# A change to a kernel

A Trainium2 kernel in raw Bass for eight cores. Each change is traced through the code before it is run; then its result is given, and at the end why.

## The inputs

From the reference program:

~~~python
kernel_name = 'mk_prb_d1_jaxref_1024_0112c8'
def setup_inputs(seed: int = 0):
    np.random.seed(seed)
    _w = jnp.asarray
    def _L0_attn_setup():
        import jax, jax.numpy as jnp
        import numpy as np
        B, T = (4, 2048)
        D_MODEL = 1024
        N_HEADS = 8
        HEAD_DIM = 256
        KV_LRANK = 64
        def _orthogonalize_per_head(w):
            chunks = w.reshape(N_HEADS, HEAD_DIM, D_MODEL)
            def ns(m):
                A = m @ m.T
                Bm = 1.5 * jnp.eye(HEAD_DIM, dtype=m.dtype) - 0.5 * A
                return Bm @ m
            return jax.vmap(ns)(chunks).reshape(w.shape)
        key = jax.random.key(seed)
        ks = jax.random.split(key, 6)
        def lin(k, out_dim, in_dim):
            bound = 1.0 / np.sqrt(in_dim)
            return jax.random.uniform(k, (out_dim, in_dim), jnp.float32, -bound, bound)
        Wq = _orthogonalize_per_head(lin(ks[0], N_HEADS * HEAD_DIM, D_MODEL))
        return {'x': jax.random.normal(ks[1], (B, T, D_MODEL), jnp.float32), 'Wq': Wq, 'Wkv_down': lin(ks[2], KV_LRANK, D_MODEL), 'Wk_up': lin(ks[3], N_HEADS * HEAD_DIM, KV_LRANK), 'Wv_up': lin(ks[4], N_HEADS * HEAD_DIM, KV_LRANK), 'Wo': lin(ks[5], D_MODEL, N_HEADS * HEAD_DIM)}
    _L0_attn_in = _L0_attn_setup()
    def _L0_ffn_setup():
        import jax, jax.numpy as jnp
        import numpy as np
        BLOCK = 16
        _GRID = jnp.array([0.0, 0.5, 1.0, 1.5, 2.0, 3.0, 4.0, 6.0], dtype=jnp.float32)
        _MID = jnp.array([0.25, 0.75, 1.25, 1.75, 2.5, 3.5, 5.0], dtype=jnp.float32)
        def fp4_quant_dequant(x):
            shape = x.shape
            xb = x.reshape(shape[:-1] + (shape[-1] // BLOCK, BLOCK))
            scale = jnp.max(jnp.abs(xb), axis=-1, keepdims=True) / 6.0
            scale = jnp.maximum(scale, jnp.float32(1e-12))
            xn = xb / scale
            idx = jnp.searchsorted(_MID, jnp.abs(xn))
            q = _GRID[idx] * jnp.sign(xn) * scale
            return q.reshape(shape)
        def fp4_linear(x, w):
            xq = fp4_quant_dequant(x)
            wq = fp4_quant_dequant(w)
            return jnp.einsum('bsk,nk->bsn', xq, wq)
        key = jax.random.key(seed)
        k1, k2, k3, k4 = jax.random.split(key, 4)
        H, I = (1024, 2816)
        x = jax.random.normal(k1, (4, 4096, H), dtype=jnp.float32)
        w_gate = jax.random.normal(k2, (I, H), dtype=jnp.float32) * 0.02
        w_up = jax.random.normal(k3, (I, H), dtype=jnp.float32) * 0.02
        w_down = jax.random.normal(k4, (H, I), dtype=jnp.float32) * 0.02
        return {'x': x, 'w_gate': w_gate, 'w_up': w_up, 'w_down': w_down}
    _L0_ffn_in = _L0_ffn_setup()
    _d = {
        "L0_attn_x": _L0_attn_in["x"],
        "L0_attn_Wq": _L0_attn_in["Wq"],
        "L0_attn_Wkv_down": _L0_attn_in["Wkv_down"],
        "L0_attn_Wk_up": _L0_attn_in["Wk_up"],
        "L0_attn_Wv_up": _L0_attn_in["Wv_up"],
        "L0_attn_Wo": _L0_attn_in["Wo"],
        "L0_ffn_w_gate": _L0_ffn_in["w_gate"],
        "L0_ffn_w_up": _L0_ffn_in["w_up"],
        "L0_ffn_w_down": _L0_ffn_in["w_down"],
    }
    _x0 = _d["L0_attn_x"]
    _d["L0_attn_x"] = jax.random.normal(jax.random.fold_in(jax.random.key(seed), 1), (4, 4096, 1024), dtype=_x0.dtype)
    del _x0
    return _d
~~~

## The kernel

This version passes the check below. Parts that the changes do not touch are left out, as marked.

~~~python
import numpy as np
import contextlib
import concourse.bass as bass
import concourse.mybir as mybir
from concourse.bass_utils import run_bass_kernel_spmd
F32 = mybir.dt.float32
BF16 = mybir.dt.bfloat16
AF = mybir.ActivationFunctionType
ALU = mybir.AluOpType
AX = mybir.AxisListType
D = 1024
TC = 2048
TB = 4096
NH, HD = 8, 256
DQ = NH * HD
LR = 64
IF = 2816
KC = D // 128
SCALE = 1.0 / 16.0
BOUND2 = (SCALE * 1.02) ** 2
GRID = 2.0 ** 19
SIX = 6.0 * GRID
KADD = 12.5 * 2.0 ** 38
SHRINK = 1.0 - 2.0 ** -22
HCH = [(0, 512), (512, 512), (1024, 512), (1536, 512), (2048, 512), (2560, 256)]
HGR = [(0, 1024), (1024, 1024), (2048, 768)]
ORD = [0, 2, 1, 3, 4, 5, 6, 7, 8, 9, 10, 11, 12, 13, 14, 15]
VO_AT = {4: 0, 5: 1, 6: 2, 7: 3}
LOADS = [("x", 0), ("x", 1), ("x", 2), ("x", 3), ("w", 0), ("w", 1), ("x", 4), ("x", 5), ("w", 2), ("w", 3),
         ("x", 6), ("x", 7), ("w", 4), ("w", 5), ("w", 6), ("w", 7)] + [("x", p) for p in range(8, 16)]
LOAD_OF = {v: m for m, v in enumerate(LOADS)}
JOBS = """T0 T1 K0 T2 T3 K1 W0 Q00 Q01 T4 T5 K2 Q02 W1 Q10 Q11 Q12 T6 T7 K3 Q03 Q13 W2 Q20 Q21 Q22 T8 Q23 W3 T9
          Q30 T10 K4 Q31 T11 Q32 T12 K5 Q33 T13 T14 K6 K7 T15 K8""".split()
KCH = [(512 * c, 512) for c in range(7)] + [(3584, 256), (3840, 256)]
KBANK = [6, 7, 6, 7, 6, 7, 6, 7, 7]
KLAST = [0, 1, 2, 3, 4, 5, 6, 8]
QGROUPS = [["Q00"], ["Q01"], ["Q02", "Q10"], ["Q11"], ["Q12", "Q03"], ["Q13", "Q20"], ["Q21"], ["Q22"],
           ["Q23", "Q30"], ["Q31"], ["Q32"], ["Q33"]]
QGROUP_OF = {q: g for g, qs in enumerate(QGROUPS) for q in qs}
UNITS = [("x", t, 0, D) for t in ORD[:2]]
KA = len(UNITS)
UNITS += [("g", i, 0, D) for i in range(22)] + [("u", i, 0, D) for i in range(22)]
K_GU = len(UNITS)
K_D = K_GU
UNITS += [("d", i, c0, cl) for i in range(8) for c0, cl in HGR]
KF = len(UNITS)
for _i in range(16):
    if _i >= 1 and _i + 1 < 16:
        UNITS.append(("x", ORD[_i + 1], 0, D))
    UNITS += [("h", _i, c0, cl) for c0, cl in HGR]
NU = len(UNITS)
UNIT_OF = {u[:3]: k for k, u in enumerate(UNITS)}
EARLY = UNIT_OF[("h", 1, 0)]
EVENTS = [(it, c) for it in range(16) for c in range(32)]
NE = len(EVENTS)
def mains_before(job):
    return sum({"K": 1, "Q": 1, "W": 2}.get(b[0], 0) for b in JOBS[:JOBS.index(job)])
def norms_before(job):
    return sum(1 for b in JOBS[:JOBS.index(job)] if b[0] in "KQ")
def norms_of(job):
    return norms_before(job) + 1
def att_units(it):
    n = KF - KA
    return range(KA + n * it // 16, KA + n * (it + 1) // 16)
def loads_before(k):
    return sum(1 for m in range(k % 3, k, 3) if m >= KA and UNITS[m][0] != "h")
def tokens_upto(k):
    return sum(1 for m in range(k + 1) if UNITS[m][0] == "x")
def at_once(k):
    return k == NU - 1 or (UNITS[k][:1] == ("h",) and UNITS[k][2] == HGR[2][0] and UNITS[k + 1][0] == "h")
class Count:
    def __init__(self):
        self.n = 0
    def up(self):
        self.n += 1
        return self.n
def build_program():
    nc = bass.Bass("TRN2", target_bir_lowering=False, dynamic_dma_scratch_size=8192)
    x_tok = nc.dram_tensor("x_tok", [16, 128, 2, D], F32, kind="ExternalInput").ap()
    Wq = nc.dram_tensor("Wq", [8, 128, 2, D], F32, kind="ExternalInput").ap()
    WkvT2 = nc.dram_tensor("WkvT2", [128, KC * 2 * LR], F32, kind="ExternalInput").ap()
    Wku = nc.dram_tensor("Wku", [128, 16 * LR], F32, kind="ExternalInput").ap()
    Wvu = nc.dram_tensor("Wvu", [128, 16 * LR], F32, kind="ExternalInput").ap()
    WoT = nc.dram_tensor("WoT", [4, 128, 4, D], F32, kind="ExternalInput").ap()
    Wg = nc.dram_tensor("Wg", [IF, D], F32, kind="ExternalInput").ap()
    Wu = nc.dram_tensor("Wu", [IF, D], F32, kind="ExternalInput").ap()
    Wd = nc.dram_tensor("Wd", [D, IF], F32, kind="ExternalInput").ap()
    constD = nc.dram_tensor("constD", [128, 168], F32, kind="ExternalInput").ap()
    o_out = nc.dram_tensor("o_out", [TC, D], F32, kind="ExternalOutput").ap()
    xq_scr = nc.dram_tensor("xq_scr", [TC, D], BF16, kind="Internal").ap()
    sums_scr = nc.dram_tensor("sums_scr", [16, 1024], F32, kind="Internal").ap()
    rcp_scr = nc.dram_tensor("rcp_scr", [16, 1024], F32, kind="Internal").ap()
    es = contextlib.ExitStack()
    def sem(name):
        return es.enter_context(nc.semaphore(name))
    def sems(name, n):
        return [sem(f"{name}{i}") for i in range(n)]
    def at(name, shape, dt, off):
        return nc.alloc_sbuf_tensor_at(name, shape, dt, offset=off)
    R0 = 8448
    WgT = at("WgT", [128, KC, IF], BF16, R0)
# ... lines 102 to 124 left out
    P = [at(f"P{i}", [128, D], BF16, R4 + 18432 + 2048 * i) for i in range(4)]
    xnb = [at(f"xnb{i}", [128, D], BF16, R4 + 18432 + 2048 * i) for i in range(4)]
    xo = [at(f"xo{i}", [128, D], F32, R4 + 18432 + 4096 * i) for i in range(2)]
    sraw = at("sraw", [128, 512], F32, R4 + 26624)
    hqo = wqo + [at("hqo2", [128, D], BF16, R4 + 28672)]
    st = [at(f"st{i}", [128, 2, 2, 6], F32, R4 + 26624 + 96 * i) for i in range(2)]
    mv = at("mv", [128, 32, 2], F32, R4 + 26816)
    sd = at("sd", [128, 32], F32, R4 + 27072)
    km = at("km", [128, 8], F32, R4 + 27200)
    qm = at("qm", [128, 12], F32, R4 + 27424)
    kmx = at("kmx", [128, 1], F32, R4 + 27264)
    qmx = at("qmx", [128, 1], F32, R4 + 27296)
    b2 = at("b2", [128, 1], F32, R4 + 27328)
    bs = at("bs", [128, 1], F32, R4 + 27360)
    diag = at("diag", [128, 8], F32, R4 + 27392)
    rbc = at("rbc", [128, 512], F32, R4 + 28672)
    sq = [at(f"sq{i}", [128, 512], BF16, R4 + 28672 + 1024 * i) for i in range(2)]
    xqT = [at(f"xqT{i}", [128, KC, 128], BF16, R4 + (30720, 26624)[i]) for i in range(2)]
    const = at("const", [128, 168], F32, R4 + 30720)
    ident = at("ident", [128, 128], BF16, R4 + 31392)
    sel = at("sel", [128, 32], BF16, R4 + 31648)
    selk = at("selk", [128, 128], BF16, R4 + 31712)
    ones = at("ones", [128, 128], F32, R4 + 31968)
    R5 = R4 + 32768
    powr = at("powr", [128, 4], F32, R5)
    negB = at("negB", [128, 4], F32, R5 + 32)
    rstd = at("rstd", [128, 32], F32, R5 + 64)
    nmr = at("nmr", [128, 32], F32, R5 + 192)
    bm2 = at("bm2", [128, 64, 2], F32, R5 + 320)
    bmgs = [at(f"bmg{i}", [128, 64], F32, (R5 + 832, R5 + 1088, R5 + 1536)[i]) for i in range(3)]
    rcp = at("rcp", [128, 64], F32, R2 + 16384)
    rs = at("rs", [128, 2, 8], F32, R5 + 1344)
    rrs = at("rrs", [128, 2, 8], F32, R5 + 1408)
    ps = es.enter_context(nc.psum_tensor("ps", [128, 8, 512], F32))
    psT = ps.bitcast(BF16)
    d_const, d_wkv, d_wku, d_wvu = [sem(n) for n in ("d_const", "d_wkv", "d_wku", "d_wvu")]
    d_x = sems("d_x", 7)
    d_xl, d_sl = sem("d_xl"), sem("d_sl")
    d_latn = sems("d_latn", 8)
    s_cast, s_wcast, s_qmax, s_kmax = [sem(n) for n in ("cast", "wcast", "qmax", "kmax")]
    d_woj = sems("d_woj", 4)
    d_win = sems("d_win", 3)
    d_qo = sems("d_qo", 2)
    d_ho = sems("d_ho", 3)
    d_sum, d_rs, d_rcp, d_rbc = [sem(n) for n in ("d_sum", "d_rs", "d_rcp", "d_rbc")]
    d_xqT = sems("d_xqT", 2)
    d_xo = sems("d_xo", 2)
    d_st = sems("d_st", 2)
    s_prep, s_con, s_mv, s_sd, s_nm, s_rs, s_apply, s_tr, s_trev = [
        sem(n) for n in ("prep", "con", "mv", "sd", "nm", "rs", "apply", "tr", "trev")]
    s_main, s_mainev, s_wab, s_wabev, s_sq, s_nrm = [
        sem(n) for n in ("main", "mainev", "wab", "wabev", "sq", "nrm")]
    s_b2, s_bs, s_diag, s_bb, s_negb = [sem(n) for n in ("b2", "bs", "diag", "bb", "negb")]
    s_sco, s_exp, s_av, s_sev, s_rec, s_ctx, s_vo, s_voev = [
        sem(n) for n in ("sco", "exp", "av", "sev", "rec", "ctx", "vo", "voev")]
    s_dv, s_w, s_mp, s_ma, s_q, s_f, s_xn = [sem(n) for n in ("dv", "w", "mp", "ma", "q", "f", "xn")]
    s_gu, s_sil, s_h, s_dn, s_out = [sem(n) for n in ("gu", "sil", "h", "dn", "out")]
    def tokens(t):
        return x_tok[t // 2, :, t % 2, :]
    def pair_landed(p):
        m = LOAD_OF[("x", p)]
        return d_x[m % 7], 16 * (m // 7 + 1)
    def unit_rows(k):
        kind, i, c0, cl = UNITS[k]
        if kind == "x":
            return tokens(i)
        return {"g": Wg, "u": Wu, "d": Wd}[kind][i * 128:(i + 1) * 128, c0:c0 + cl]
    def out_of(k):
        if k < KF:
            return wqo[k % 2], d_qo[k % 2], 16 * (k // 2)
        return hqo[(k - KF) % 3], d_ho[(k - KF) % 3], 16 * ((k - KF) // 3)
    def bmg(k):
        return bmgs[k % 3]
    N_MAIN = 9 + 16 + 8
    with nc.Block() as blk:
        @blk.sync
        def _(e):
            def load_part(m):
                kind, i = LOADS[m]
                if m >= 7:
                    before, b = LOADS[m - 7]
                    if before == "w":
                        e.wait_ge(s_cast, b + 1)
                    else:
                        e.wait_ge(s_apply, 2 * b + 2)
                        if b < KA:
                            e.wait_ge(s_xn, b + 1)
                if kind == "w":
                    e.dma_start(out=xr[m % 7][:, :, :], in_=Wq[i]).then_inc(d_x[m % 7], 16)
                elif i < 15:
                    e.dma_start(out=xr[m % 7][:, :, :], in_=x_tok[i]).then_inc(d_x[m % 7], 16)
                else:
                    e.dma_start(out=xr[m % 7][:, 0, :], in_=tokens(30)).then_inc(d_x[m % 7], 16)
                    e.dma_start(out=xr[m % 7][:, 1, :], in_=tokens(31)).then_inc(d_xl, 16)
            def load(k):
                if k > 2:
                    e.wait_ge(s_q, k - 2)
                e.dma_start(out=win[k % 3][:, 0:UNITS[k][3]], in_=unit_rows(k)).then_inc(d_win[k % 3], 16)
            def put(k):
                kind, i, c0, cl = UNITS[k]
                e.wait_ge(s_f, k + 1)
                buf, done, _ = out_of(k)
                if kind == "x":
                    e.dma_start(out=xq_scr[i * 128:(i + 1) * 128, :], in_=buf[:, :]).then_inc(done, 16)
                    return
                if kind == "g":
                    dst = WgT[:, :, i * 128:(i + 1) * 128]
                elif kind == "u":
                    dst = WuT[:, :, i * 128:(i + 1) * 128]
                elif kind == "d":
                    dst = WdT[:, c0 // 128:(c0 + cl) // 128, i * 128:(i + 1) * 128]
                else:
                    dst = hqT[i % 2][:, c0 // 128:(c0 + cl) // 128, :]
                e.dma_start(out=dst, in_=buf[:, 0:cl], transpose=True).then_inc(done, 16)
            def lat_transpose(c):
                e.wait_ge(s_mainev, mains_before(f"K{KLAST[c]}") + 1)
                e.dma_start(out=latN[:, c * 512:(c + 1) * 512].rearrange("p (k m) -> p k m", m=128)[:, :, 64:128],
                            in_=latT2[0:64, c * 512:(c + 1) * 512], transpose=True).then_inc(d_latn[c], 16)
            def load_xqT(i):
                t = ORD[i]
                _, done, before = out_of(UNIT_OF[("x", t, 0)])
                e.wait_ge(done, before + 16)
                e.dma_start(out=xqT[i % 2][:, :, :], in_=xq_scr[t * 128:(t + 1) * 128, :], transpose=True).then_inc(d_xqT[i % 2], 16)
            e.dma_start(out=const[:], in_=constD).then_inc(d_const, 16)
            for m in range(len(LOADS)):
# ... lines 250 to 258 left out
            e.wait_ge(s_wcast, 2)
            load(KA)
            put(1)
            load(KA + 1)
            load(KA + 2)
            for c in range(2, 8):
                lat_transpose(c)
            for k in range(KA, KF):
                if k == KA:
                    e.wait_ge(s_main, N_MAIN)
                if k == K_D:
# ... lines 270 to 278 left out
            for k in range(KF, NU):
                kind, i, c0, _ = UNITS[k]
                if kind == "h" and c0 == 0 and i >= 2:
                    e.wait_ge(s_dn, i - 1)
                if kind == "h" and c0 == 0 and k + 3 < NU and UNITS[k + 3][0] == "x":
                    load(k + 3)
                put(k)
# ... lines 286 to 292 left out
        def _(e):
# ... lines 294 to 296 left out
            e.memset(selk[:], 0.5).then_inc(s_prep, 1)
            e.memset(bm2[:, :, 1], 6e-12).then_inc(s_prep, 1)
            e.memset(latN[:].rearrange("p (k m) -> p k m", m=128)[:, :, 0:64], 1.0).then_inc(s_prep, 1)
            def rescale(k):
                F = UNITS[k][3]
                NB = F // 16
                dst, done, before = out_of(k)
                e.wait_ge(s_q, k + 1)
                if before:
                    e.wait_ge(done, before)
                e.tensor_tensor(out=dst[:, 0:F].rearrange("p (b w) -> p b w", w=16),
                                in0=Mb[k % 2][:, 0:F].rearrange("p (b w) -> p b w", w=16),
                                in1=bmg(k)[:, 0:NB].unsqueeze(2).broadcast_to([128, NB, 16]),
                                op=ALU.mult).then_inc(s_f, 1)
            def normal(k, src):
                c = UNITS[k][1]
                e.tensor_scalar(out=win[k % 3][:, :], in0=src, scalar1=nmr[:, c:c + 1], scalar2=rstd[:, c:c + 1],
                                op0=ALU.add, op1=ALU.mult).then_inc(s_xn, 1)
            e.wait_ge(s_prep, 6)
            def inverse_deviation(n, c0, cl):
                c = slice(c0, c0 + cl)
                e.wait_ge(s_mv, n + 1)
                e.tensor_scalar(out=sd[:, c], in0=mv[:, c, 1], scalar1=1e-5, scalar2=1.0, op0=ALU.add,
                                op1=ALU.mult).then_inc(s_sd, 1)
                e.tensor_scalar(out=nmr[:, c], in0=mv[:, c, 0], scalar1=-1.0, scalar2=1.0, op0=ALU.mult,
                                op1=ALU.mult).then_inc(s_nm, 1)
                e.wait_ge(s_sd, n + 1)
                e.tensor_tensor(out=rstd[:, c], in0=sd[:, c], in1=powr[:, 0:cl], op=ALU.pow).then_inc(s_rs, 1)
                e.wait_ge(s_nm, n + 1)
                e.wait_ge(s_rs, n + 1)
            def apply(t):
                if t >= 4:
                    e.wait_ge(s_tr, t - 3)
                e.tensor_scalar(out=xnb[t % 4][:, :], in0=xr[LOAD_OF[("x", t // 2)] % 7][:, t % 2, :],
                                scalar1=nmr[:, t:t + 1], scalar2=rstd[:, t:t + 1], op0=ALU.add,
                                op1=ALU.mult).then_inc(s_apply, 1)
            for p in range(15):
                inverse_deviation(p, 2 * p, 2)
                apply(2 * p)
                apply(2 * p + 1)
                if p < KA:
                    if p == 1:
                        e.wait_ge(s_wcast, 1)
                    normal(p, xr[LOAD_OF[("x", p)] % 7][:, 0, :])
            for t in (30, 31):
                inverse_deviation(t - 15, t, 1)
                apply(t)
            e.wait_ge(s_b2, 1)
            e.tensor_tensor(out=bs[:, :], in0=b2[:, :], in1=powr[:, 2:3], op=ALU.pow).then_inc(s_bs, 1)
            def load_wo(n):
                j, h = n // 2, 2 * (n % 2)
                e.dma_start(out=WoB[:, 4 * j + h:4 * j + h + 2, :], in_=WoT[j, :, h:h + 2, :]).then_inc(d_woj[j], 16)
            def sums_out(it):
                e.wait_ge(s_sev, it + 1)
                for a in range(2):
                    e.dma_start(out=sums_scr[it:it + 1, a * 512:(a + 1) * 512],
                                in_=sraw[64 * a:64 * a + 1, :]).then_inc(d_sum, 16)
            def sums_spread(it):
                e.wait_ge(d_sum, 32 * (it + 1))
                e.dma_start(out=rs[:, it % 2, :],
                            in_=sums_scr[it:it + 1, :].rearrange("o (p f) -> (o p) f", p=128)).then_inc(d_rs, 16)
            def inverse_out(it):
                e.wait_ge(s_rec, it + 1)
                e.dma_start(out=rcp_scr[it:it + 1, :].rearrange("o (p f) -> (o p) f", p=128),
                            in_=rrs[:, it % 2, :]).then_inc(d_rcp, 16)
            def inverse_spread(it):
                e.wait_ge(d_rcp, 16 * (it + 1))
                if it >= 1:
                    e.wait_ge(s_ctx, it)
                e.dma_start(out=rbc[0:64, :], in_=rcp_scr[it:it + 1, 0:512].broadcast_to([64, 512])).then_inc(d_rbc, 16)
                e.dma_start(out=rbc[64:128, :], in_=rcp_scr[it:it + 1, 512:1024].broadcast_to([64, 512])).then_inc(d_rbc, 16)
            def square(k):
                cl = UNITS[k][3]
                e.wait_ge(s_w, k + 1)
                if k >= 2:
                    e.wait_ge(s_f, k - 1)
                e.tensor_tensor(out=Mb[k % 2][:, 0:cl], in0=win[k % 3][:, 0:cl], in1=win[k % 3][:, 0:cl],
                                op=ALU.mult).then_inc(s_mp, 1)
            PIECES = {(0, 0): 0, (0, 1): 1, (0, 2): 2, (0, 3): 3, (1, 2): 4, (1, 3): 5, (2, 2): 6, (2, 3): 7}
            e.wait_ge(s_main, N_MAIN)
            e.dma_start(out=Wvu_b[:].rearrange("p c l -> p (c l)"), in_=Wvu).then_inc(d_wvu, 16)
            for it in range(16):
                for step, k in enumerate(att_units(it)):
                    if (it, step) in PIECES:
                        load_wo(PIECES[(it, step)])
                    if it >= 1 and step == 0:
                        sums_out(it - 1)
                    if it >= 1 and step == 1:
                        inverse_out(it - 1)
                    square(k)
                    if it >= 1 and step == 0:
                        sums_spread(it - 1)
                    if it >= 1 and step == 1:
                        inverse_spread(it - 1)
            sums_out(15)
            sums_spread(15)
            inverse_out(15)
            inverse_spread(15)
            e.wait_ge(s_av, 512)
            def load_xo(i):
                if i >= 2:
                    e.wait_ge(d_st[i % 2], 16 * (i // 2))
                e.dma_start(out=xo[i % 2][:, :], in_=tokens(ORD[i])).then_inc(d_xo[i % 2], 16)
            def store(i):
                t = ORD[i]
                e.wait_ge(s_out, i + 1)
                e.dma_start(out=o_out[t * 128:(t + 1) * 128, :], in_=xo[i % 2][:, :]).then_inc(d_st[i % 2], 16)
            load_xo(0)
            load_xo(1)
            for k in (KF - 2, KF - 1):
                e.wait_ge(out_of(k)[1], out_of(k)[2] + 16)
            for k in range(KF, NU):
                kind, i, c0, _ = UNITS[k]
                if k == KF + 2:
                    e.wait_ge(s_ctx, 16)
                if not at_once(k):
                    e.wait_ge(s_w, k + 2)
                rescale(k)
                if kind == "h" and c0 == 0 and i >= 2:
                    store(i - 2)
                if kind == "h" and c0 == HGR[1][0] and i >= 2:
                    load_xo(i)
                if kind == "h" and c0 == 0 and k + 3 < NU and UNITS[k + 3][0] == "x":
                    e.wait_ge(d_win[k % 3], 16 * (loads_before(k + 3) + 1))
                    normal(k + 3, win[k % 3][:, :])
            store(14)
            e.wait_ge(s_out, 16)
            e.dma_start(out=o_out[ORD[15] * 128:(ORD[15] + 1) * 128, 0:512], in_=xo[1][:, 0:512]).then_inc(d_st[1], 16)
            e.wait_ge(d_st[0], 128)
            e.wait_ge(d_st[1], 128)
        @blk.tensor
        def _(e):
            def transposes(p):
                for t in (2 * p, 2 * p + 1):
                    e.wait_ge(s_apply, t + 1)
                    if t >= 2:
                        e.wait_ge(s_trev, t - 1)
                    for c in range(KC):
                        mm = e.transpose(psT[:, 2 + t % 2, c * 128:(c + 1) * 128],
                                         xnb[t % 4][:, c * 128:(c + 1) * 128], ident[:, :])
                    mm.then_inc(s_tr, 1)
            def norm(job):
                r = norms_before(job)
                e.wait_ge(s_sq, r + 1)
                if job[0] == "K":
                    ci = int(job[1:])
                    if 2 <= ci < 8:
                        e.wait_ge(s_kmax, ci - 1)
                    c0, cl = KCH[ci]
                    s0 = c0 % 512
                    e.matmul(ps[:, KBANK[ci], s0:s0 + cl], selk[:, :], sq[r % 2][:, 0:cl],
                             start=True, stop=True).then_inc(s_nrm, 1)
                else:
                    j, g = int(job[1]), QGROUP_OF[job]
                    if g >= 2:
                        e.wait_ge(s_qmax, g - 1)
                    e.matmul(ps[32 * j:32 * j + 32, 4 + g % 2, :], sel[:, :], sq[r % 2][:, :],
                             start=True, stop=True).then_inc(s_nrm, 1)
            def main(job, w, c0, cl):
                n = mains_before(job)
                if n >= 2:
                    e.wait_ge(s_mainev, n - 1)
                for kc in range(KC):
                    mm = e.matmul(ps[:, n % 2, 0:cl], w(kc), xnT[:, kc, c0:c0 + cl],
                                  start=(kc == 0), stop=(kc == KC - 1))
                mm.then_inc(s_main, 1)
# ... lines 463 to 481 left out
            def keep_running(n):
                for _ in range(n):
                    e.matmul(ps[:, 7, 0:128], selk[:, :], ident[:, :], start=True, stop=True)
            IDLE = {"T0": 64, "T1": 16, "K0": 16, "W0": 32, "T2": 16}
            last = None
# ... lines 487 to 508 left out
            def scores(ev):
                it, c = EVENTS[ev]
                qc, j = it // 4, it % 4
                for a in range(2):
                    r = slice(64 * a, 64 * a + 64)
                    mm = e.matmul(ps[:, 2 * (ev % 2) + a, :], latT2[r, c * 128:(c + 1) * 128],
                                  qT[r, j, qc * 512:(qc + 1) * 512], start=True, stop=True)
                mm.then_inc(s_sco, 1)
            def wvo(it, n, m):
                j, b = VO_AT[it], 4 + 2 * ((it + 1) % 2)
                if n == 0 and m == 0:
                    e.wait_ge(d_wvu, 16)
                    e.wait_ge(d_woj[j], 32)
                    e.wait_ge(s_ctx, it)
                for h in range(2):
                    hc = (2 * j + h) * 2 + m
                    mm = e.matmul(ps[h * 64:(h + 1) * 64, b + n, :], Wvu_b[:, hc, :],
                                  WoB[:, hc, n * 512:(n + 1) * 512], start=(m == 0), stop=(m == 1))
                if n == 1 and m == 1:
                    mm.then_inc(s_vo, 1)
            def context(ev):
                it, c = EVENTS[ev]
                if c == 0 and it >= 2:
                    e.wait_ge(s_ctx, it - 1)
                if c == 0 and it - 1 in VO_AT:
                    e.wait_ge(s_voev, VO_AT[it - 1] + 1)
                if it == 0 and c % 4 == 0:
                    e.wait_ge(d_latn[c // 4], 16)
                b = 4 + 2 * (it % 2)
# ... lines 538 to 545 left out
            e.wait_ge(s_diag, 1)
            e.matmul(ps[:, 6, 0:8], ones[:, :], diag[:, :], start=True, stop=True).then_inc(s_bb, 1)
            for ev in range(2, NE + 2):
                e.wait_ge(s_exp, ev - 1)
# ... lines 550 to 552 left out
                it, c = EVENTS[ev - 2]
                if it in VO_AT and 27 <= c < 31:
                    wvo(it, (c - 27) // 2, (c - 27) % 2)
            def gate_up(t):
# ... lines 557 to 621 left out
        def _(e):
            e.preload_act_table(AF.Exp)
            def evict_t(p):
                for t in (2 * p, 2 * p + 1):
                    e.wait_ge(s_tr, t + 1)
                    e.activation(out=xnT[:, :, t * 128:(t + 1) * 128],
                                 in_=psT[:, 2 + t % 2, :].rearrange("p (c n) -> p c n", c=KC),
                                 func=AF.Identity).then_inc(s_trev, 1)
            def evict_main(job, dst, cl):
                n, r = mains_before(job), norms_before(job)
                src = ps[:, n % 2, 0:cl]
                e.wait_ge(s_main, n + 1)
                if r >= 2:
                    e.wait_ge(s_nrm, r - 1)
                e.activation(out=sq[r % 2][:, 0:cl], in_=src, func=AF.Square).then_inc(s_sq, 1)
                e.activation(out=dst, in_=src, func=AF.Identity).then_inc(s_mainev, 1)
            def evict_wab(job):
                n, j = mains_before(job), int(job[1])
                for half in range(2):
                    e.wait_ge(s_main, n + half + 1)
                    e.activation(out=Wab[:, j, 4 * half:4 * half + 4, :].rearrange("p k m -> p (k m)"),
                                 in_=ps[:, (n + half) % 2, :], func=AF.Identity).then_inc(s_mainev, 1)
            def square(k):
                cl = UNITS[k][3]
                e.wait_ge(s_w, k + 1)
                if k >= 2:
                    e.wait_ge(s_f, k - 1)
                e.activation(out=Mb[k % 2][:, 0:cl], in_=win[k % 3][:, 0:cl], func=AF.Square).then_inc(s_ma, 1)
            for job in JOBS:
# ... lines 651 to 663 left out
                    j, qc = int(job[1]), int(job[2])
                    evict_main(job, qT[:, j, qc * 512:(qc + 1) * 512], 512)
            e.wait_ge(s_negb, 1)
            for ev in range(NE):
                src = ps[:, 2 * (ev % 2):2 * (ev % 2) + 2, :]
                it, c = EVENTS[ev]
                g = 32 * it + c
                if g >= 4:
                    e.wait_ge(s_av, g - 3)
                e.wait_ge(s_sco, ev + 1)
                j = it % 4
                e.activation(out=P[g % 4][:, :].rearrange("p (c n) -> p c n", c=2), in_=src, func=AF.Exp,
                             bias=negB[:, j:j + 1], scale=SCALE).then_inc(s_exp, 1)
                if c == 1 and it - 1 in VO_AT:
                    j = VO_AT[it - 1]
                    e.wait_ge(s_vo, j + 1)
                    e.activation(out=Wvo[:, j, :].rearrange("p (c n) -> p c n", c=2),
                                 in_=ps[:, 6 - 2 * (j % 2):8 - 2 * (j % 2), :], func=AF.Identity).then_inc(s_voev, 1)
            e.preload_act_table(AF.Silu)
            def silu(i, g):
                for ci in (2 * g, 2 * g + 1):
                    cg, cl = 6 * i + ci, HCH[ci][1]
                    e.wait_ge(s_gu, cg + 1)
                    if cg >= 2:
                        e.wait_ge(s_h, cg - 1)
                    e.activation(out=gs[cg % 2][:, 0:cl], in_=ps[:, 2 * (cg % 3), 0:cl], func=AF.Silu).then_inc(s_sil, 1)
            for i in range(16):
                k1 = UNIT_OF[("h", i, 0)]
                if k1 == EARLY:
                    silu(i, 0)
                if UNITS[k1 - 1][0] == "x":
                    square(k1 - 1)
                if k1 != EARLY:
                    silu(i, 0)
                silu(i, 1)
                square(k1)
                silu(i, 2)
                square(k1 + 1)
                square(k1 + 2)
        @blk.vector
        def _(v):
            dv = Count()
            def blocks(k):
                F = UNITS[k][3]
                return win[k % 3][:, 0:F].rearrange("p (b w) -> p b w", w=16)
            def block_max(k):
                NB = UNITS[k][3] // 16
                v.tensor_reduce(out=bm2[:, 0:NB, 0], in_=blocks(k), axis=AX.X, op=ALU.max,
                                apply_absolute_value=True).then_inc(s_dv, 1)
                if k >= 3:
                    v.wait_ge(s_f, k - 2)
                v.wait_ge(s_dv, dv.up())
                v.tensor_reduce(out=bmg(k)[:, 0:NB], in_=bm2[:, 0:NB, :], axis=AX.X, op=ALU.max).then_inc(s_dv, 1)
                v.wait_ge(s_dv, dv.up())
                v.reciprocal(rcp[:, 0:NB], bmg(k)[:, 0:NB]).then_inc(s_dv, 1)
                return dv.up()
            def to_unit(k, ready):
                NB = UNITS[k][3] // 16
                v.wait_ge(s_dv, ready)
                v.scalar_tensor_tensor(out=blocks(k), in0=blocks(k), scalar=-SHRINK * SIX,
                                       in1=rcp[:, 0:NB].unsqueeze(2).broadcast_to([128, NB, 16]),
                                       op0=ALU.mult, op1=ALU.mult).then_inc(s_w, 1)
            def to_grid_up(k):
                F = UNITS[k][3]
                if KA <= k < KF:
                    v.wait_ge(s_mp, k - KA + 1)
                else:
                    v.wait_ge(s_ma, k + 1 if k < KA else KA + k - KF + 1)
                v.scalar_tensor_tensor(out=win[k % 3][:, 0:F], in0=Mb[k % 2][:, 0:F], scalar=KADD,
                                       in1=win[k % 3][:, 0:F], op0=ALU.add, op1=ALU.add).then_inc(s_dv, 1)
                return dv.up()
            def to_grid_down(k, up):
                F = UNITS[k][3]
                v.wait_ge(s_dv, up)
                v.scalar_tensor_tensor(out=Mb[k % 2][:, 0:F], in0=Mb[k % 2][:, 0:F], scalar=KADD,
                                       in1=win[k % 3][:, 0:F], op0=ALU.add, op1=ALU.subtract).then_inc(s_q, 1)
            def to_grid(k):
                to_grid_down(k, to_grid_up(k))
            def from_grid(k):
                F = UNITS[k][3]
                NB = F // 16
                dst, done, before = out_of(k)
                v.wait_ge(s_q, k + 1)
                if before:
                    v.wait_ge(done, before)
                v.scalar_tensor_tensor(out=dst[:, 0:F].rearrange("p (b w) -> p b w", w=16),
                                       in0=Mb[k % 2][:, 0:F].rearrange("p (b w) -> p b w", w=16),
                                       scalar=1.0 if UNITS[k][0] == "x" else 1.0 / (SIX * SIX),
                                       in1=bmg(k)[:, 0:NB].unsqueeze(2).broadcast_to([128, NB, 16]),
                                       op0=ALU.mult, op1=ALU.mult).then_inc(s_f, 1)
            def key_norms(c):
                v.wait_ge(s_nrm, norms_of(f"K{KLAST[c]}"))
                v.tensor_reduce(out=km[:, c:c + 1], in_=ps[:, 6 + c % 2, :], axis=AX.X, op=ALU.max).then_inc(s_kmax, 1)
            def query_norms(g):
                v.wait_ge(s_nrm, norms_of(QGROUPS[g][-1]))
                v.tensor_reduce(out=qm[:, g:g + 1], in_=ps[:, 4 + g % 2, :], axis=AX.X, op=ALU.max).then_inc(s_qmax, 1)
            def statistics(n, p, tiles):
                for a in tiles:
                    for hf in range(2):
                        v.bn_stats(out=st[n % 2][:, a, hf, :],
                                   in_=xr[LOAD_OF[("x", p)] % 7][:, a, hf * 512:(hf + 1) * 512]).then_inc(s_dv, 1)
                        dv.up()
                v.wait_ge(s_dv, dv.n)
                for a in tiles[:-1]:
                    v.bn_aggr(out=mv[:, 2 * p + a, :], in_=st[n % 2][:, a, :, :]).then_inc(s_dv, 1)
                    dv.up()
                v.bn_aggr(out=mv[:, 2 * p + tiles[-1], :], in_=st[n % 2][:, tiles[-1], :, :]).then_inc(s_mv, 1)
            def pair(p):
                v.wait_ge(*pair_landed(p))
                v.wait_ge(s_dv, dv.n)
                if p >= 2:
                    v.wait_ge(s_mv, p - 1)
                statistics(p, p, (0, 1))
            def cast(j):
                for h in (2 * j, 2 * j + 1):
                    m = LOAD_OF[("w", h)]
                    v.wait_ge(d_x[m % 7], 16 * (m // 7 + 1))
                    if j >= 2:
                        v.wait_ge(s_main, mains_before(f"W{j - 2}") + 2)
                    v.tensor_copy(out=Wq_b[j % 2][:, 2 * (h % 2):2 * (h % 2) + 2, :], in_=xr[m % 7][:, :, :]).then_inc(s_cast, 1)
            def token_unit(k):
                v.wait_ge(s_xn, k + 1)
                to_unit(k, block_max(k))
                v.wait_ge(s_w, k + 1)
                v.tensor_tensor(out=Mb[k % 2][:, :], in0=win[k % 3][:, :], in1=win[k % 3][:, :],
                                op=ALU.mult).then_inc(s_ma, 1)
                to_grid(k)
                from_grid(k)
# ... lines 792 to 823 left out
            pair(11)
            query_norms(6)
            pair(12)
            query_norms(7)
            pair(13)
            pair(14)
            query_norms(8)
            v.wait_ge(*pair_landed(15))
            v.wait_ge(s_dv, dv.n)
            v.wait_ge(s_mv, 14)
            statistics(15, 15, (0,))
            v.wait_ge(d_xl, 16)
            v.wait_ge(s_mv, 15)
            statistics(16, 15, (1,))
            key_norms(4)
            query_norms(9)
            token_unit(1)
            query_norms(10)
            key_norms(5)
            query_norms(11)
            v.wait_ge(d_win[KA % 3], 16 * (loads_before(KA) + 1))
            to_unit(KA, block_max(KA))
            key_norms(6)
            key_norms(7)
            v.wait_ge(s_kmax, 8)
            v.wait_ge(s_qmax, len(QGROUPS))
            v.tensor_reduce(out=kmx[:, :], in_=km[:, :], axis=AX.X, op=ALU.max).then_inc(s_dv, 1)
            dv.up()
            v.tensor_reduce(out=qmx[:, :], in_=qm[:, :], axis=AX.X, op=ALU.max).then_inc(s_dv, 1)
            v.wait_ge(s_dv, dv.up())
            v.tensor_scalar(out=b2[:, :], in0=qmx[:, :], scalar1=kmx[:, 0:1], scalar2=BOUND2,
                            op0=ALU.mult, op1=ALU.mult).then_inc(s_b2, 1)
            v.wait_ge(s_bs, 1)
            v.tensor_scalar(out=diag[:, :], in0=const[:, 0:8], scalar1=bs[:, 0:1], scalar2=-1.0,
                            op0=ALU.mult, op1=ALU.mult).then_inc(s_diag, 1)
            v.wait_ge(s_bb, 1)
            v.tensor_reduce(out=negB[:, :], in_=ps[:, 6, 0:8].rearrange("p (j a) -> p j a", a=2), axis=AX.X,
                            op=ALU.min).then_inc(s_negb, 1)
            def sums_evict(it):
                v.wait_ge(s_av, 32 * (it + 1))
                if it >= 1:
                    v.wait_ge(d_sum, 32 * it)
                v.tensor_copy(out=sraw[:, :], in_=ps[:, 5 + 2 * (it % 2), :]).then_inc(s_sev, 1)
            def recip(it):
                v.wait_ge(d_rs, 16 * (it + 1))
                v.reciprocal(rrs[:, it % 2, :], rs[:, it % 2, :]).then_inc(s_rec, 1)
            def context_evict(it):
                qc, j = it // 4, it % 4
                v.wait_ge(d_rbc, 32 * (it + 1))
                v.tensor_tensor(out=qT[:, j, qc * 512:(qc + 1) * 512], in0=ps[:, 4 + 2 * (it % 2), :], in1=rbc[:, :],
                                op=ALU.mult).then_inc(s_ctx, 1)
            for it in range(16):
                for step, k in enumerate(att_units(it)):
                    if k == KA:
                        continue
                    v.wait_ge(d_win[k % 3], 16 * (loads_before(k) + 1))
                    inverted = block_max(k)
                    up = to_grid_up(k - 1)
                    if k - 2 >= KA:
                        from_grid(k - 2)
                    to_grid_down(k - 1, up)
                    if it >= 1 and step == 0:
                        sums_evict(it - 1)
                    if it >= 1 and step == 1:
                        recip(it - 1)
                    if it >= 1 and step == 3:
                        context_evict(it - 1)
                    to_unit(k, inverted)
            up = to_grid_up(KF - 1)
            from_grid(KF - 2)
            to_grid_down(KF - 1, up)
            from_grid(KF - 1)
            sums_evict(15)
            def add(i):
                v.wait_ge(s_dn, i + 1)
                v.wait_ge(d_xo[i % 2], 16 * (i // 2 + 1))
                v.tensor_tensor(out=xo[i % 2][:, :].rearrange("p (c n) -> p c n", c=2),
                                in0=xo[i % 2][:, :].rearrange("p (c n) -> p c n", c=2), in1=ps[:, 6:8, :],
                                op=ALU.add).then_inc(s_out, 1)
            def products(k):
                _, i, g0, _ = UNITS[k]
                for ci in (g0 // 512, g0 // 512 + 1):
                    cg = 6 * i + ci
                    c0, cl = HCH[ci]
                    v.wait_ge(s_sil, cg + 1)
                    v.tensor_tensor(out=win[k % 3][:, c0 - g0:c0 - g0 + cl], in0=gs[cg % 2][:, 0:cl],
                                    in1=ps[:, 2 * (cg % 3) + 1, 0:cl], op=ALU.mult).then_inc(s_h, 1)
            for k in range(KF, NU):
                kind, i, g0, _ = UNITS[k]
                if kind == "x":
                    if k + 1 == EARLY:
                        products(EARLY)
                    v.wait_ge(s_xn, tokens_upto(k))
                else:
                    if k != EARLY:
                        products(k)
                    v.wait_ge(s_h, 6 * i + g0 // 512 + 2)
                inverted = block_max(k)
                if k > KF and not at_once(k - 1):
                    to_grid(k - 1)
                to_unit(k, inverted)
                if k == KF:
                    recip(15)
                if k == KF + 1:
                    context_evict(15)
                if kind == "h" and g0 == 0 and i >= 2:
                    add(i - 2)
                if at_once(k):
                    to_grid(k)
            add(14)
            v.wait_ge(d_xo[1], 16 * 8)
            for n in range(2):
                v.wait_ge(s_dn, 16 + n)
                v.tensor_tensor(out=xo[1][:, n * 512:(n + 1) * 512], in0=xo[1][:, n * 512:(n + 1) * 512],
                                in1=ps[:, n, :], op=ALU.add).then_inc(s_out, 1)
    es.close()
    return nc
def make_inputs(inputs):
    x = np.asarray(inputs["L0_attn_x"], np.float32)
# ... lines 943 to 956 left out
    def rows(w, n):
        return np.ascontiguousarray(w.reshape(-1, n, 128, w.shape[1]).transpose(0, 2, 1, 3))
    shared = dict(
        Wq=rows(Wq, 2), WkvT2=rows(np.concatenate([Wkv.T, Wkv.T], 1), 8).reshape(128, -1),
# ... lines 961 to 964 left out
    for c in range(8):
# ... lines 966 to 970 left out
        in_maps.append(m)
    return in_maps
def kernel(**inputs):
    in_maps = make_inputs(inputs)
    nc = build_program()
    res = run_bass_kernel_spmd(nc, in_maps, core_ids=list(range(8)))
    out = np.empty((4, TB, D), np.float32)
    for c in range(8):
        b, hf = c // 2, c % 2
        out[b, hf * TC:(hf + 1) * TC] = np.asarray(res.results[c]["o_out"], np.float32)
    return out
~~~

## The check

Each version is built for the chip and then run in the instruction-level simulator with its race detector on. The run must end, and the outputs must be finite and agree with the reference within bounds. A version can fail by a data race, a semaphore race, a deadlock, NaN or inf, wrong values, a read of memory that it has not written, or a refusal by the build. The simulator fills memory that was never written with NaN and refuses most reads of bytes that still belong to an earlier tile. The race detector takes semaphore waits and drains, with what follows from them, as order. Queue order serves between TensorE's matmuls and transposes, except in the row-tile case below; on another engine it does not order a compute instruction's write after an earlier compute instruction's read, whatever the distance. It also counts as data races, when nothing orders them, two engines on one PSUM bank and 32-partition quadrant, reads included; two matmuls from different row tiles of one tiling mode into one bank and quadrant; and two Pool instructions in which different Q7 cores both read or both write the same 16 partitions, the cores being counted from each operand's start partition. A wait on an engine's compute instruction covers its earlier compute instructions. Most reads of SBUF or PSUM bytes last written under another tensor's name are refused, padding included.

## Change 1, to the kernel above

~~~diff
--- before.py
+++ after.py
@@ -178,6 +178,7 @@
     s_sco, s_exp, s_av, s_sev, s_rec, s_ctx, s_vo, s_voev = [
         sem(n) for n in ("sco", "exp", "av", "sev", "rec", "ctx", "vo", "voev")]
     s_dv, s_w, s_mp, s_ma, s_q, s_f, s_xn = [sem(n) for n in ("dv", "w", "mp", "ma", "q", "f", "xn")]
+    s_bm, s_cl = sem("bm"), sem("cl")
     s_gu, s_sil, s_h, s_dn, s_out = [sem(n) for n in ("gu", "sil", "h", "dn", "out")]
     def tokens(t):
         return x_tok[t // 2, :, t % 2, :]
@@ -372,6 +373,13 @@
                     e.wait_ge(s_f, k - 1)
                 e.tensor_tensor(out=Mb[k % 2][:, 0:cl], in0=win[k % 3][:, 0:cl], in1=win[k % 3][:, 0:cl],
                                 op=ALU.mult).then_inc(s_mp, 1)
+            def clamp(k):
+                NB = UNITS[k][3] // 16
+                if k >= 3:
+                    e.wait_ge(s_f, k - 2)
+                e.wait_ge(s_bm, k - KA)
+                e.tensor_scalar(out=bmg(k)[:, 0:NB], in0=bm2[:, 0:NB, 0], scalar1=6e-12, scalar2=1.0, op0=ALU.max,
+                                op1=ALU.mult).then_inc(s_cl, 1)
             PIECES = {(0, 0): 0, (0, 1): 1, (0, 2): 2, (0, 3): 3, (1, 2): 4, (1, 3): 5, (2, 2): 6, (2, 3): 7}
             e.wait_ge(s_main, N_MAIN)
             e.dma_start(out=Wvu_b[:].rearrange("p c l -> p (c l)"), in_=Wvu).then_inc(d_wvu, 16)
@@ -379,15 +387,16 @@
                 for step, k in enumerate(att_units(it)):
                     if (it, step) in PIECES:
                         load_wo(PIECES[(it, step)])
+                    if k > KA:
+                        clamp(k)
                     if it >= 1 and step == 0:
                         sums_out(it - 1)
                     if it >= 1 and step == 1:
+                        sums_spread(it - 1)
                         inverse_out(it - 1)
+                    if it >= 1 and step == 2:
+                        inverse_spread(it - 1)
                     square(k)
-                    if it >= 1 and step == 0:
-                        sums_spread(it - 1)
-                    if it >= 1 and step == 1:
-                        inverse_spread(it - 1)
             sums_out(15)
             sums_spread(15)
             inverse_out(15)
@@ -717,6 +726,14 @@
                 v.wait_ge(s_dv, dv.up())
                 v.reciprocal(rcp[:, 0:NB], bmg(k)[:, 0:NB]).then_inc(s_dv, 1)
                 return dv.up()
+            def unit_max(k):
+                v.tensor_reduce(out=bm2[:, 0:UNITS[k][3] // 16, 0], in_=blocks(k), axis=AX.X, op=ALU.max,
+                                apply_absolute_value=True).then_inc(s_bm, 1)
+            def inverse(k):
+                NB = UNITS[k][3] // 16
+                v.wait_ge(s_cl, k - KA)
+                v.reciprocal(rcp[:, 0:NB], bmg(k)[:, 0:NB]).then_inc(s_dv, 1)
+                return dv.up()
             def to_unit(k, ready):
                 NB = UNITS[k][3] // 16
                 v.wait_ge(s_dv, ready)
@@ -877,10 +894,11 @@
                     if k == KA:
                         continue
                     v.wait_ge(d_win[k % 3], 16 * (loads_before(k) + 1))
-                    inverted = block_max(k)
-                    up = to_grid_up(k - 1)
+                    unit_max(k)
                     if k - 2 >= KA:
                         from_grid(k - 2)
+                    up = to_grid_up(k - 1)
+                    inverted = inverse(k)
                     to_grid_down(k - 1, up)
                     if it >= 1 and step == 0:
                         sums_evict(it - 1)
~~~

### Trace

1. The diff, in its order.
 - New semaphores `s_bm` and `s_cl`.
 - Pool gains `clamp(k)`: it reads `bm2[:, 0:NB, 0]`, writes `bmg(k)`, waits on `s_f` and `s_bm`, and increments `s_cl`.
 - The Pool loop calls `clamp(k)` for `k > KA`. `sums_spread` moves from after `square` at step 0 to before `inverse_out` at step 1. `inverse_spread` moves from the end of step 1 to step 2.
 - Vector gains `unit_max(k)` (writes `bm2` column 0, increments `s_bm`) and `inverse(k)` (waits `s_cl`, writes `rcp`, increments `s_dv`).
 - In the Vector attention loop these replace `block_max(k)`; `from_grid(k-2)` now comes before `to_grid_up(k-1)`.

2. Constants. `KA` = 2 and `KF` = 2 + 44 + 24 = 70, so 68 units are spread over 16 iterations, 4 or 5 each (it 0: k = 2..5; it 3: 14..18; it 15 ends at 69). Step 3 therefore exists in every iteration. Semaphores: the lists add to 87, and 89 is below the 256 on the core, of which some are reserved.

3. Is the new Pool operand legal? `clamp` is a `tensor_scalar` in fp32, SBUF to SBUF, shape [128, NB] on both sides, with immediates and ops max and mult. Input step is two fp32 elements, inside the row. No PSUM is involved. Other Pool code uses `tensor_scalar` and two ops likewise. All operands start at partition 0, so each Q7 core keeps to its own 16 partitions. The value is max(amax, 6e-12), times 1.0; the old reduce over `bm2[:, 0:NB, :]` took the maximum with the memset column 6e-12. They agree.

4. Do the counts meet? The first `unit_max` is k = 3 and gives `s_bm` = 1; `clamp(3)` waits `k - KA` = 1; `s_cl` becomes 1; `inverse(3)` waits 1. At k = 36 all are 34, at k = 69 all are 67. Unit 2 is skipped on both sides (`continue`; `if k > KA`), its `bmg` and `rcp` having come from the earlier `block_max(KA)`. Each semaphore has one incrementing engine, so no foreign increment can meet a wait.

5. Is single-buffered `bm2` overwritten while Pool still reads it? `unit_max(k+1)` writes column 0. Vector passed `v.wait_ge(s_cl, k - KA)` in trip k, so `clamp(k)` has finished. At k = 3 the former reader is the second reduce of `block_max(2)`, whose `s_dv` value was waited for. At k = 70 `block_max` writes again, after `inverse(69)` waited `s_cl` 67. Column 1 is untouched.

6. Is `bmg` slot k%3 free at `clamp(k)`? Readers of unit k-3 are its reciprocal and its `from_grid`. `e.wait_ge(s_f, k - 2)` is the increment of `from_grid(k-3)`, which also covers the earlier reciprocal. k = 3: `s_f` 1, token unit 0. k = 4: `s_f` 2, token unit 1. k = 5: `s_f` 3, `from_grid(2)` in trip 4. k = 69: `s_f` 67, in trip 68. Afterwards `block_max(70)` waits `s_f` 68. Readers of new data: `inverse(k)` waits `s_cl`, and `from_grid(k)` runs two trips later on the same engine.

7. `block_max` is gone, and with it two `s_dv` waits that also ordered `rcp`. Can `inverse(k)` overwrite `rcp` while `to_unit(k-1)` reads? The check does not take queue order on Vector as ordering a compute instruction's write after an earlier compute instruction's read, so a wait or an explicit drain is needed. `to_unit(k-1)` precedes `unit_max(k)` on Vector; `clamp(k)` waits for `s_bm` of that reduce; `inverse(k)` waits for `s_cl`. A wait on `unit_max(k)` covers the earlier `to_unit(k-1)`. The same path orders the in-place write of `to_unit(k)` after the read by `unit_max(k)`. `to_unit(k)` waits for the reciprocal's own `s_dv` count.

8. Are the `s_dv` numbers still right? In one trip `to_grid_up` takes n, then the reciprocal n+1. `to_grid_down` waits n and `to_unit` waits n+1. `unit_max` no longer increments `s_dv` and does not call `dv.up`, so counter and semaphore stay equal. All increments come from Vector, whose queue is strict FIFO by the Trainium skill.

9. Moved `from_grid(k-2)`. It waits `s_q >= k-1`, from trip k-1, and reads `Mb[(k-2)%2]`, while `to_grid_up(k-1)` uses `Mb[(k-1)%2]` and `win[(k-1)%3]`. No byte is shared. `to_grid_up(k-1)` waits `s_mp` = k-2, that is `square(k-1)`, which itself waited `s_w` = k; that orders its in-place write of `win` after `to_unit(k-1)`. Square(k) waits `s_f >= k-1`, met by this `from_grid`. The output wait concerns the put of unit k-4, released in trip k-2; the sync lines between are partly left out, but `from_grid` already preceded `to_grid_down(k-1)`, whose `s_q` is the only release that trip gave sync besides `s_f`.

10. Could Pool and Vector block each other? Trip 3: Pool does `square(2)` (`s_w` 3 given earlier), `load_wo(1)`, `clamp(3)`. Vector does `unit_max(3)`, no `from_grid`, up(2) on `s_mp` 1, inverse on `s_cl` 1, down(2), `to_unit(3)`, which frees `square(3)`. `clamp(k)` needs only this trip's first Vector instruction and the previous trip's `s_f`. Last trip: `square(69)` then frees `to_grid_up(69)` after the loop.

11. The sums chain, it = 1 (k = 6..9). Step 0: `clamp(6)`, then `sums_out(0)` waits `s_sev` 1; `sums_evict(0)` lies after `inverse(6)` and before `to_unit(6)`, so the clamp is already past. Step 1: `clamp(7)`, `sums_spread(0)` waits `d_sum` 32 and issues; Vector's `recip(0)` waits `d_rs` 16 after `inverse(7)`; `inverse_out(0)` then gets `s_rec` 1. The spread precedes `inverse_out`, so no cycle. Step 2: `inverse_spread(0)`; step 3: `context_evict(0)` waits `d_rbc` 32. At it = 15 the same with 15 in each count.

12. Buffers of that chain. `sums_spread(it-1)` writes `rs[(it-1)%2]`, last read by `recip(it-3)`; Pool waited its `s_rec` in `inverse_out(it-3)`. `recip(it-1)` overwrites `rrs` read by the DMA of `inverse_out(it-3)`: `inverse_spread(it-3)` waited `d_rcp`, and `context_evict(it-3)` waited its `d_rbc` two iterations back on Vector. `rbc` is guarded by `s_ctx`. `sraw` keeps its `d_sum` wait. Tensor needs `s_ctx` at `wvo(it)` and at `context` of later iterations; evict (it-1) needs only `s_av` of it-1, so that loop stays open.

13. Weighing. No access was left without an order and no wait without its increment. The riskiest new access is the reciprocal into the single `rcp` after its two old waits were removed; `v.wait_ge(s_cl, k - KA)` closes it through `s_bm`. Left-out sync and context lines depend on counts the change keeps. A pass is expected.

Verdict before the run: it passes the check (chance of passing: 88 in 100).

### Result

The version passed the check.

## Why change 1 passed

A near version deadlocked:

~~~text
DeadlockException: Deadlock detected!
simulate(): machine quiescent with 5 timeline(s) still parked — deadlock:
  Core 0: PL waits for DVE, DVE waits for PL.
  Core 0: PL is stuck at I-901 (EventSemaphore, just before kernel.py:353): sev (Sem170) is 0 and must be >= 1. DVE I-11474 (TensorCopy, kernel.py:884) would add 1, but comes 5 instructions after I-11469, where DVE is stuck; 15 more instructions would add to it.
  Core 0: DVE is stuck at I-11469 (EventSemaphore, just before kernel.py:736): cl (Sem183) is 3 and must be >= 4. PL I-906 (TensorScalarPtr, kernel.py:381) would add 1, but comes 5 instructions after I-901, where PL is stuck; 63 more instructions would add to it.
[cut]
~~~

From that version to this one:

~~~diff
--- before.py
+++ after.py
@@ -388,15 +388,14 @@
                     if (it, step) in PIECES:
                         load_wo(PIECES[(it, step)])
+                    if k > KA:
+                        clamp(k)
                     if it >= 1 and step == 0:
                         sums_out(it - 1)
                     if it >= 1 and step == 1:
+                        sums_spread(it - 1)
                         inverse_out(it - 1)
-                    if k > KA:
-                        clamp(k)
+                    if it >= 1 and step == 2:
+                        inverse_spread(it - 1)
                     square(k)
-                    if it >= 1 and step == 0:
-                        sums_spread(it - 1)
-                    if it >= 1 and step == 1:
-                        inverse_spread(it - 1)
             sums_out(15)
             sums_spread(15)
~~~

The easiest break is the new mutual dependence of Pool and Vector inside one trip. At it 1, step 0 (k = 6), Pool's `sums_out(0)` waits `s_sev` 1, which `sums_evict(0)` gives. Vector issues that eviction only after `inverse(6)`, which waits `s_cl` 4, given by `clamp(6)`.

The passing version puts `clamp(k)` ahead of `sums_out(it - 1)`. `clamp(6)` needs only `s_bm` 4 from Vector's first instruction of the trip and `s_f` 4 from the trip before, so the chain runs forward. The same holds at step 1: `clamp(7)` precedes `inverse_out(0)`, whose `s_rec` comes from `recip(0)`, behind `inverse(7)`.

The near version called `clamp(k)` after both. Its message shows the cycle: PL I-901 finds `sev` at 0 and needs 1, DVE I-11469 finds `cl` at 3 (units 3, 4, 5) and needs 4, and each producer, I-906 and I-11474, sits 5 instructions behind its own engine's stall. The rule comes from the code and the message: an in-order engine cannot reach an increment that lies behind its own unmet wait.

The kernel before the change had `sums_out` early too. There, ahead of `sums_evict(it - 1)`, Vector's trip needed from Pool only `s_mp` of `square(k-1)`, issued in Pool's previous trip.

Moving the two spreads is not what breaks this cycle. A version with `clamp(k)` first and the spreads in their old places is not shown.

On a chip. No chip run of this version is shown, and a pass in the simulator leaves that open.

The trace in hindsight. Steps 10 and 11 decided it: step 11 states that `sums_evict(0)` lies behind `inverse(6)`, with the clamp already past.

Step 11 is false in "the same with 15 in each count". At it = 15, `s_sev` and `s_rec` are 15, but the waits are `d_sum` 480, `d_rs` 240 and `d_rbc` 480.

Step 12 is false in "evict (it-1) needs only `s_av` of it-1": `sums_evict(it-1)` also waits `d_sum` 32·(it-1) for it of 2 or more, and `context_evict(it-1)` waits `d_rbc`.

Step 13 called the `rcp` reuse riskiest; the near run shows the clamp's place was a real trap.

Steps 9 and 12 touch left-out sync and context lines. The pass settles those in the simulator only.

To carry over. When part of one engine's chain moves to a second in-order engine, check that the new instruction stands ahead of every wait there whose increment the first engine issues only after consuming the new result.
